# Graph attention layer with per-destination softmax, output projection and residual

A Trainium2 kernel in raw Bass, and a series of changes to it. Each change is traced through the code, then its result is given.

`node_pass` normalises and projects the nodes into `q_tab` and `v_tab`, and `edge_pass` then walks 13 chunks of 128 edge positions per partition, eight units to a chunk. TensorE forms keys and picks destination queries with one-hot matmuls, GPSIMD gathers source queries, and VectorE reduces the products to `logits`. About one chunk behind, ScalarE and VectorE run each unit v through `stage`, `running_max`, `exps`, `running_sums` and `take_sums`; the last writes three of 24 running maxima and sums per kind into one of the two halves of `rows`. `store` sends finished chunks from `rows` to `state` on the Activation queue, with `rows_ready` counting units (plus one for the initial memset) and `rows_out` gaining 16 per DMA. `finish_runs` mends rows of `state` with carried values, and `out_pass` gathers the state at each node's last edge, projects it and adds the residual.

## The inputs

The reference program's inputs, by name, type and shape:

~~~text
x: float32 [12500, 128]
src: int32 [212500]
dst: int32 [212500]
edge_attr_128: float32 [212500, 128]
edge_weight1: float32 [212500, 1]
L0_gnn_Wq: float32 [128, 128]
L0_gnn_bq: float32 [128]
L0_gnn_Wk: float32 [128, 128]
L0_gnn_bk: float32 [128]
L0_gnn_Wv: float32 [128, 128]
L0_gnn_bv: float32 [128]
L0_gnn_Wo: float32 [128, 128]
L0_gnn_bo: float32 [128]
L0_gnn_lam: float32 []
~~~

## The kernel

This version passes the check below. Parts that the changes do not touch are left out, as marked.

~~~python
from contextlib import ExitStack
import concourse.bass as bass
from concourse import mybir
ALU = mybir.AluOpType
ACT = mybir.ActivationFunctionType
AX_X = mybir.AxisListType.X
F32 = mybir.dt.float32
I32 = mybir.dt.int32
BF16 = mybir.dt.bfloat16
P = 128
N, E, F = 12500, 212500, 128
H, D = 8, 16
SCALE = 1.0 / D ** 0.5
EPS = 1e-5
SLOPE = 0.1
NT = -(-N // P)
NPAD = P * NT
HALF = NT // 14
NSTEP = NT // HALF
NCH = -(-E // (P * P))
T = NCH * P
EPAD = P * T
SUP = 16
NSUP = P // SUP
GRP = 4
NG = SUP // GRP
CH = 3 * H
CPS = CH // NSUP
W1 = P + 1
ROW = 3 * CH
BIG = 2.0 ** 100
NN = NT + 1
NCOL = NCH * NSUP
LB = 11
NB = NN // LB
TINY = 2.0 ** -63
assert NCOL >= NN and NB * LB == NN and NB % 2
def need(eng, sem, n):
    if not isinstance(n, int) or n > 0:
        eng.wait_ge(sem, n)
def gnn_kernel(nc, x, idx, dst_rows, dst_prev, dst_first, ea, dist, wqvT, bqv, wkT, bk, woT, bo, lam, ident_in,
               iota_in, square_in, out):
    q_tab = nc.dram_tensor("q_tab", (NPAD + P, F), F32, kind="Internal").ap()
    near_tab = nc.dram_tensor("near_tab", (3, EPAD), BF16, kind="Internal").ap()
    v_tab = nc.dram_tensor("v_tab", (NPAD, F), F32, kind="Internal").ap()
    state = nc.dram_tensor("state", (EPAD, ROW), F32, kind="Internal").ap()
# ... lines 47 to 51 left out
    with ExitStack() as ctx:
        def sb(name, shape, dt=F32):
            return ctx.enter_context(nc.sbuf_tensor(name, shape, dt))
        def sem(name):
            return ctx.enter_context(nc.semaphore(name))
# ... lines 57 to 76 left out
def node_pass(nc, env):
# ... lines 78 to 82 left out
    NLOAD = 9
    with ExitStack() as ctx:
        def sb(name, shape, dt=F32):
            return ctx.enter_context(nc.sbuf_tensor(name, shape, dt))
        def psum(name, shape):
            return ctx.enter_context(nc.psum_tensor(name, shape, F32))
        def sem(name):
            return ctx.enter_context(nc.semaphore(name))
# ... lines 91 to 156 left out
        def _(sp):
            sp.dma_start(dst_i[:, 0, :], dst_rows.rearrange("(p c) i -> p (c i)", p=P)).then_inc(dst_in, 16)
            sp.dma_start(dst_i[:, 1, :], dst_prev).then_inc(dst_in, 16)
            sp.dma_start(first_i[:, :], dst_first[:, 0:T].to_broadcast([P, T])).then_inc(first_in, 16)
            sp.dma_start(ident[:, :], env["ident_in"]).then_inc(consts, 16)
            sp.dma_start(nid[:, :], env["iota_in"]).then_inc(consts, 16)
            sp.dma_start(wqv_sb[:, :], env["wqvT"]).then_inc(consts, 16)
            sp.dma_start(bqv_sb[:, :], env["bqv"].to_broadcast([P, 2 * F])).then_inc(consts, 16)
            sp.dma_start(wk_sb[:, :], env["wkT"]).then_inc(consts, 16)
            sp.dma_start(bk_f[:, :], env["bk"]).then_inc(consts, 16)
            sp.dma_start(square_sb[:, :], env["square_in"]).then_inc(consts, 16)
            sp.dma_start(lam_sb[:, :], env["lam"].to_broadcast([P, 1])).then_inc(consts, 16)
            sp.dma_start(dist_sb[:, :], env["dist"]).then_inc(consts, 16)
            def step_pair(w):
                for b in range(2):
                    k = 2 * w + b
                    need(sp, h_ready, k - 1)
                    sp.dma_start(xs[:, b, :, :], x_v[:, bass.ds(k * HALF * F, HALF * F)]).then_inc(x_in[b], 16)
            def store_pair(w):
                for b in range(2):
                    k = 2 * w + b
                    sp.wait_ge(qv_copied, k + 1)
                    sp.dma_start(q_v[:, bass.ds(k * HALF * F, HALF * F)], qs[:, b, :, :]).then_inc(q_out[b], 16)
                    sp.dma_start(v_v[:, bass.ds(k * HALF * F, HALF * F)], vs[:, b, :, :]).then_inc(q_out[b], 16)
            step_pair(0)
            with sp.Fori(1, NSTEP // 2) as w:
                step_pair(w)
                store_pair(w - 1)
            store_pair(NSTEP // 2 - 1)
            sp.wait_ge(bk_ready, 1)
            for j in range(3):
                for g in range(GRP):
                    sp.dma_start(bk3_sb[j:j + 1, g * F:(g + 1) * F], bk_parts[:, j, :]).then_inc(bk_out, 16)
            sp.wait_ge(zeros_ready, 1)
            sp.dma_start(q_tab[NPAD:NPAD + P, :], zeros[:, :]).then_inc(bk_out, 16)
            sp.wait_ge(near_ready, 3)
            for j in range(3):
                sp.dma_start(near_tab[j:j + 1, :].rearrange("o (p t) -> (o p) t", p=P), near[:, j, :]
                             ).then_inc(near_out, 16)
            sp.wait_ge(near_out, 48)
            sp.wait_ge(bk_out, 16 * (3 * GRP + 1))
            for b in range(2):
                sp.wait_ge(q_out[b], 32 * (NSTEP // 2))
            sp.wait_ge(consts, 16 * NLOAD)
        @block.scalar
        def _(act):
            def node_step(k, b):
                act.wait_ge(mv_ready, k + 1)
                nc.scalar.activation(sd[:, b, :], mv[:, b, :, 1], ACT.Sqrt, bias=eps_sb[:, 0:1]).then_inc(sd_ready, 1)
                act.wait_ge(nmr_ready, k + 1)
                for j in range(HALF):
                    h = nc.scalar.activation(hb[:, b, j, :], xs[:, b, j, :], ACT.Relu, bias=nmr[:, b, j:j + 1],
                                             scale=rstd[:, b, j:j + 1])
                h.then_inc(h_ready, 1)
                act.wait_ge(hT_ready, k + 1)
                nc.scalar.copy(hT[:, b, :, :], hT_ps[:, 0:HALF, :]).then_inc(hT_copied, 1)
            act.wait_ge(made, 2)
            with act.Fori(0, NSTEP // 2) as w:
                for b in range(2):
                    node_step(2 * w + b, b)
            act.wait_ge(clipped_ready, 1)
            nc.scalar.activation(lnd[:, :], clipped[:, :], ACT.Ln).then_inc(ln_ready, 1)
            act.wait_ge(ln_ready, 1)
            nc.scalar.activation(power[:, :], lnd[:, :], ACT.Exp, scale=lam_sb[:, 0:1]).then_inc(power_ready, 1)
        @block.tensor
        def _(pe):
            def node_step(k, b):
                pe.wait_ge(h_ready, k + 1)
                need(pe, hT_copied, k)
                for j in range(HALF):
                    t = nc.tensor.transpose(hT_ps[:, j, :], hb[:, b, j, :], ident[:, :])
                t.then_inc(hT_ready, 1)
                pe.wait_ge(hT_copied, k + 1)
                need(pe, qv_copied, k)
                for j in range(HALF):
                    m = nc.tensor.matmul(qv_ps[:, j, :], hT[:, b, j, :], wqv_sb[:, :], start=True, stop=True)
                m.then_inc(qv_ready, 1)
            pe.wait_ge(consts, 16 * NLOAD)
            node_step(0, 0)
            node_step(1, 1)
            with pe.Fori(1, NSTEP // 2) as w:
                for b in range(2):
                    node_step(2 * w + b, b)
        @block.vector
        def _(dve):
# ... lines 242 to 244 left out
            def normalise(k, b):
                dve.wait_ge(sd_ready, k + 1)
                nc.vector.reciprocal(rstd[:, b, :], sd[:, b, :]).then_inc(rstd_ready, 1)
                dve.wait_ge(rstd_ready, k + 1)
                nc.vector.scalar_tensor_tensor(out=nmr[:, b, :], in0=mv[:, b, :, 0], scalar=-1.0, in1=rstd[:, b, :],
                                               op0=ALU.mult, op1=ALU.mult).then_inc(nmr_ready, 1)
            def node_stats(k, w, b):
                dve.wait_ge(x_in[b], 16 * (w + 1))
                for j in range(HALF):
                    s = nc.vector.bn_stats(stats[:, b, j, :], xs[:, b, j, :])
                s.then_inc(stat_step, 1)
                dve.wait_ge(stat_step, k + 1)
                dve.sem_inc(dve_turns, 1)
                for j in range(HALF):
                    a = nc.vector.bn_aggr(mv[:, b, j, :], stats[:, b, j, :])
                a.then_inc(mv_ready, 1)
            def take_qv(k, w, b):
                dve.wait_ge(qv_ready, k + 1)
                need(dve, q_out[b], 32 * w)
                for o, c0 in ((qs, 0), (vs, F)):
                    c = nc.vector.tensor_tensor(o[:, b, :, :], qv_ps[:, 0:HALF, c0:c0 + F],
                                                bqv_sb[:, None, c0:c0 + F].to_broadcast([P, HALF, F]), ALU.add)
                c.then_inc(qv_copied, 1)
            def pair(w):
                for b in range(2):
                    k = 2 * w + b
                    node_stats(k, w, b)
                    normalise(k, b)
                    take_qv(k, w, b)
            dve.wait_ge(first_in, 16)
            nc.vector.tensor_copy(first_f[:, :], first_i[:, :]).then_inc(step, 1)
            dve.wait_ge(consts, 16 * NLOAD)
            nc.vector.tensor_scalar(nidh[:, :], nid[:, 0:NCOL], 0.5, None, ALU.add).then_inc(step, 1)
            dve.wait_ge(dst_in, 32)
            nc.vector.tensor_copy(dst_f[:, :], dst_i[:, 0, :]).then_inc(step, 1)
# ... lines 280 to 297 left out
            nc.vector.scalar_tensor_tensor(out=whole_pen[:, :], in0=nfirst[:, 2:3], scalar=BIG, in1=cont_pen[:, :],
                                           op0=ALU.mult, op1=ALU.add).then_inc(step, 1)
            nc.vector.tensor_tensor(nfirst[:, 3:4], nfirst[:, 0:1], nid[:, NCOL:NCOL + 1], ALU.add).then_inc(step, 1)
            dve.wait_ge(step, 14)
            nc.vector.tensor_copy(fix_i[:, :], nfirst[:, 3:4]).then_inc(step, 1)
            pair(0)
            with dve.Fori(1, NSTEP // 2) as w:
                pair(w)
            nc.vector.tensor_copy(bk_parts[:, 0, :], bk_f[:, :]).then_inc(step, 1)
# ... lines 307 to 315 left out
            nc.vector.tensor_tensor(rel[:, :].rearrange("p (c i) -> p c i", i=P),
                                    dst_f[:, :].rearrange("p (c i) -> p c i", i=P),
                                    dst_f[:, ::P].unsqueeze(2).to_broadcast([P, NCH, P]), ALU.subtract
                                    ).then_inc(step, 1)
            dve.wait_ge(step, 20)
# ... lines 321 to 335 left out
def edge_pass(nc, env, rows):
    ident, wk_sb, bk3_sb, ones3_sb, square_sb, first_f, nid, nidh = (env[k] for k in (
        "ident", "wk_sb", "bk3_sb", "ones3_sb", "square_sb", "first_f", "nid", "nidh"))
    pen, att, last_i, has = (env[k] for k in ("pen", "att", "last_i", "has"))
    q_tab, idx, ea, state_v, near_tab, dst_rows = (env[k] for k in (
        "q_tab", "idx", "ea", "state_v", "near_tab", "dst_rows"))
    dst_first = env["dst_first"]
    near_v = near_tab.rearrange("j (p t) -> j p t", p=P)
    with ExitStack() as ctx:
        def sb(name, shape, dt=F32):
            return ctx.enter_context(nc.sbuf_tensor(name, shape, dt))
        def psum(name, shape):
            return ctx.enter_context(nc.psum_tensor(name, shape, F32))
        def sem(name):
            return ctx.enter_context(nc.semaphore(name))
        ea_sb = sb("ea_sb", [P, 2, SUP * P])
        bases = sb("bases", [1, 2, P], I32)
        idx_sb = sb("idx_sb", [P, 2, SUP], I32)
        near_sb = sb("near_sb", [5, 2, SUP * P], BF16)
        window = sb("window", [P, NG, GRP, F])
        onehot = sb("onehot", [P, 2, GRP * P])
# ... lines 357 to 365 left out
        sign_out = sb("sign_out", [P, T], BF16)
        signs = sb("signs", [P, NCOL])
        tile_f = sb("tile_f", [P, NN])
        tile_i = sb("tile_i", [P, NN], I32)
# ... lines 370 to 398 left out
        sums_ready = sem("sums_ready")
        rows_ready = sem("rows_ready")
        rows_out = sem("rows_out")
        ones_ready = sem("ones_ready")
        pool_turns = sem("pool_turns1")
# ... lines 404 to 408 left out
        le_ready = sem("le_ready")
        print("SBUF left", nc.sbuf_bytes_remaining() if callable(nc.sbuf_bytes_remaining) else nc.sbuf_bytes_remaining)
        block = ctx.enter_context(nc.Block())
        def over_chunks(eng, pair):
            for c in range(3):
                pair(c, 0)
                with eng.Fori(1, NSUP // 2) as h:
                    pair(c, h)
            with eng.Fori(3, NCH) as c:
                pair(c, 0)
                with eng.Fori(1, NSUP // 2) as h:
                    pair(c, h)
        def scanned(c, h, b):
            if isinstance(c, int) and isinstance(h, int) and (c - 1) * NSUP + 2 * h + b < 1:
                return None
            return None if isinstance(c, int) and c == 0 else (c - 1) * NSUP + 2 * h + b - 1
        @block.sync
        def _(sp):
            def load_bases(c):
                sp.dma_start(bases[0:1, bass.ds(c % 2, 1), :].rearrange("p a n -> p (a n)"),
                             dst_first[:, bass.ds(c * P, P)]).then_inc(bases_in, 16)
            def pair(c, h):
                if isinstance(h, int):
                    sp.wait_ge(bases_in, 16 * (c + 1))
                    if not isinstance(c, int) or c > 0:
                        load_bases(c + 1)
                for b in range(2):
                    u = c * NSUP + 2 * h + b
                    need(sp, prods_ready, NG * (u - 1))
                    sp.dma_start(idx_sb[:, b, :], idx[bass.ds(u, 1), :, :].rearrange("a p n -> (a p) n")
                                 ).then_inc(idx_in[b], 16)
                    sp.dma_start(near_sb[0:3, b, :].rearrange("j (r i) -> j r i", r=SUP),
                                 near_v[:, bass.ds((2 * h + b) * SUP, SUP), bass.ds(c * P, P)]
                                 ).then_inc(near_in[b], 16)
                    sp.dma_start(ea_sb[:, b, :], ea[bass.ds(u, 1), :, :].rearrange("a p n -> (a p) n")
                                 ).then_inc(ea_in[b], 16)
                    for g in range(NG):
                        _, base = nc.values_load_multi_w_load_instructions(
                            bases[0:1, bass.ds(c % 2, 1), bass.ds((2 * h + b) * SUP + g * GRP, GRP)].rearrange(
                                "p a n -> p (a n)"), engines=(mybir.EngineType.SP,),
                            min_val=0, max_val=N, skip_runtime_bounds_check_because="dst is a node's number")
                        need(sp, prods_ready, NG * (u - 1) + g + 1)
                        for j in range(GRP):
                            sp.dma_start(window[:, g, j, :], q_tab[bass.ds(base[j], P), :]
                                         ).then_inc(window_in[g], 16)
            sp.wait_ge(ones_ready, 1)
            load_bases(0)
            sp.wait_ge(bases_in, 16)
            load_bases(1)
            over_chunks(sp, pair)
            sp.wait_ge(bases_in, 16 * (NCH + 1))
        @block.gpsimd
        def _(pool):
            def pair(c, h):
                for b in range(2):
                    w = c * (NSUP // 2) + h
                    u = 2 * w + b
                    pool.wait_ge(idx_in[b], 16 * (w + 1))
                    for g in range(NG):
                        need(pool, prods_ready, NG * (u - 1) + g + 1)
                        pool.sem_inc(pool_turns, 1)
                        for j in range(GRP):
                            pool.indirect_dma_start(
                                out=qpair[:, g, 0, j * F:(j + 1) * F], out_offset=None, in_=q_tab,
                                in_offset=bass.IndirectOffsetOnAxis(
                                    ap=idx_sb[:, b, g * GRP + j:g * GRP + j + 1], axis=0)
                            ).then_inc(q_in[g], 16)
            over_chunks(pool, pair)
            def batch(m, b):
                pool.wait_ge(batch_ready, m + 1)
                pool.sem_inc(pool_turns, 1)
                for j in range(LB):
                    pool.indirect_dma_start(out=rows_i[:, b, j * P:(j + 1) * P], out_offset=None, in_=dst_rows,
                                            in_offset=bass.IndirectOffsetOnAxis(ap=tile_b[:, b, j:j + 1], axis=0)
                                            ).then_inc(rows_in[b], 16)
            with pool.Fori(0, NB // 2) as m:
                batch(2 * m, 0)
                batch(2 * m + 1, 1)
            batch(NB - 1, 0)
        @block.tensor
        def _(pe):
            def squares(n, w, b, g):
                if g == 0:
                    pe.wait_ge(near_in[b], 16 * (w + 1))
                need(pe, onehot_ready, n - 1)
                nc.tensor.matmul(sq_ps[:, g % 2, :], square_sb[:, :], near_sb[:, b, g * GRP * P:(g + 1) * GRP * P],
                                 start=True, stop=True).then_inc(squares_ready, 1)
            def keys(n, w, b, g):
                if g == 0:
                    pe.wait_ge(ea_in[b], 16 * (w + 1))
                need(pe, prods_ready, n - 1)
                nc.tensor.matmul(k_ps[:, g % 2, :], ones3_sb[:, :], bk3_sb[:, :], start=True, stop=False,
                                 skip_group_check=True)
                for j in range(GRP):
                    t = g * GRP + j
                    m = nc.tensor.matmul(k_ps[:, g % 2, j * F:(j + 1) * F], ea_sb[:, b, t * P:(t + 1) * P],
                                         wk_sb[:, :], start=False, stop=True, skip_group_check=True)
                m.then_inc(k_ready, 1)
            def pick(n, u, g):
                pe.wait_ge(window_in[g], 16 * GRP * (u + 1))
                need(pe, qd_copied, n - 1)
                pe.wait_ge(onehot_ready, n + 1)
                for j in range(GRP):
                    m = nc.tensor.matmul(qd_ps[:, g % 2, j * F:(j + 1) * F], onehot[:, g % 2, j * P:(j + 1) * P],
                                         window[:, g, j, :], start=True, stop=True)
                m.then_inc(qd_ready, 1)
            def turn(v):
                pe.wait_ge(staged_ready, v + 1)
                for j in range(CPS):
                    t = nc.tensor.transpose(t_ps[:, j, :], staged[:, j, :], ident[:, :])
                t.then_inc(turned, 1)
            def pair(c, h):
                for b in range(2):
                    w = c * (NSUP // 2) + h
                    u = 2 * w + b
                    n = NG * u
                    squares(n, w, b, 0)
                    for g in range(NG):
                        if g + 1 < NG:
                            squares(n + g + 1, w, b, g + 1)
                        keys(n + g, w, b, g)
                        pick(n + g, u, g)
                        if g == 0 and scanned(c, h, b) is not None:
                            turn(scanned(c, h, b))
            over_chunks(pe, pair)
            with pe.Fori(NCOL - NSUP - 1, NCOL) as v:
                turn(v)
        @block.scalar
        def _(act):
            def pick_mask(n, g):
                act.wait_ge(squares_ready, n + 1)
                need(act, qd_ready, n - 1)
                nc.scalar.activation(onehot[:, g % 2, :], sq_ps[:, g % 2, :], ACT.Relu, bias=1.0, scale=-1.0
                                     ).then_inc(onehot_ready, 1)
            def take_qd(n, u, g):
                act.wait_ge(qd_ready, n + 1)
                need(act, prods_ready, n - NG + 1)
                nc.scalar.copy(qpair[:, g, 1, :], qd_ps[:, g % 2, :]).then_inc(qd_copied, 1)
            def count_tiles(u):
                need(act, signs_ready, u)
                nc.scalar.activation(sign_out[:, :], first_f[:, :], ACT.Sign, bias=nidh[:, bass.ds(u, 1)],
                                     scale=-1.0, accum_out=signs[:, bass.ds(u, 1)]).then_inc(signs_ready, 1)
            def stage(v):
                c, s = v // NSUP, v % NSUP
                act.wait_ge(logits_ready, NG * NSUP * (c + 1))
                nc.scalar.copy(staged[:, :, :],
                               logits[:, bass.ds(c % 2, 1), bass.ds(s * CPS, CPS), :].rearrange(
                                   "p a c i -> p (a c) i")).then_inc(staged_ready, 1)
                nc.scalar.copy(pen3[:, :, 1:W1],
                               pen[:, None, bass.ds(c * P, P)].to_broadcast([P, CPS, P]))
                act.wait_ge(rows_ready, v + 1)
                nc.scalar.copy(terms[:, 1:4, :, 0:1].rearrange("p k c o -> p k (c o)"),
                               rows[:, bass.ds((c + 1) % 2, 1), P - 1, :].rearrange("p a (k c) -> p (a k) c", k=3)[
                                   :, :, bass.ds(s * CPS, CPS)])
            def take_turned(v):
                act.wait_ge(turned, v + 1)
                nc.scalar.copy(terms[:, 1, :, 1:W1], t_ps[:, 0:CPS, :]).then_inc(terms_ready, 1)
            def exps(v):
                act.wait_ge(diffs_ready, v + 1)
                nc.scalar.activation(terms[:, 0:3:2, :, 1:W1], diffs[:, :, :, :], ACT.Exp, scale=SCALE
                                     ).then_inc(exps_ready, 1)
            def take_sums(v):
                c, s = v // NSUP, v % NSUP
                act.wait_ge(sums_ready, v + 1)
                nc.scalar.copy(
                    rows[:, bass.ds(c % 2, 1), :, :].rearrange("p a i (k c) -> p (a k) c i", k=3)[
                        :, :, bass.ds(s * CPS, CPS), :],
                    sums[:, :, :, 1:W1]).then_inc(rows_ready, 1)
            def pair(c, h):
                for b in range(2):
                    u = c * NSUP + 2 * h + b
                    v = scanned(c, h, b)
                    n = NG * u
                    pick_mask(n, 0)
                    pick_mask(n + 1, 1)
                    if v is not None:
                        stage(v)
                    take_qd(n, u, 0)
                    if v is not None:
                        take_turned(v)
                    pick_mask(n + 2, 2)
                    take_qd(n + 1, u, 1)
                    if v is not None:
                        exps(v)
                    pick_mask(n + 3, 3)
                    take_qd(n + 2, u, 2)
                    count_tiles(u)
                    take_qd(n + 3, u, 3)
                    if v is not None:
                        take_sums(v)
                        if isinstance(h, int) and b == 0:
                            store(c - 2)
            def store(c):
                act.wait_ge(rows_ready, NSUP * (c + 1) + 1)
                need(act, rows_out, 16 * c)
                act.dma_start(state_v[:, bass.ds(c * P * ROW, P * ROW)],
                              rows[:, bass.ds(c % 2, 1), :, :].rearrange("p a i r -> p (a i r)")
                              ).then_inc(rows_out, 16)
            def unit(v):
                stage(v)
                take_turned(v)
                exps(v)
                take_sums(v)
            act.wait_ge(ones_ready, 3)
            over_chunks(act, pair)
            unit(NCOL - NSUP - 1)
            store(NCH - 2)
            with act.Fori(NCOL - NSUP, NCOL) as v:
                unit(v)
            store(NCH - 1)
            act.wait_ge(rows_out, 16 * NCH)
        @block.vector
        def _(dve):
            nc.vector.memset(near_sb[:, :, :], 1.0).then_inc(ones_ready, 1)
            nc.vector.memset(rows[:, 1, P - 1, 0:CH], -BIG)
            nc.vector.memset(rows[:, 1, P - 1, CH:ROW], 0.0).then_inc(rows_ready, 1)
            nc.vector.memset(pen3[:, :, 0:1], -BIG).then_inc(ones_ready, 1)
            nc.vector.memset(terms[:, 0, :, 0:1], 0.0).then_inc(ones_ready, 1)
            def products(c, h, b, g):
                u = c * NSUP + 2 * h + b
                n = NG * u + g
                dve.wait_ge(q_in[g], 16 * GRP * (u + 1))
                need(dve, logits_ready, n - 1)
                dve.wait_ge(k_ready, n + 1)
                dve.wait_ge(qd_copied, n + 1)
                nc.vector.tensor_tensor(prod[:, g % 2, 0:2, :],
                                        k_ps[:, g % 2, :].unsqueeze(1).to_broadcast([P, 2, GRP * F]),
                                        qpair[:, g, :, :], ALU.mult)
                nc.vector.tensor_tensor(prod[:, g % 2, 2, :], qpair[:, g, 0, :], qpair[:, g, 1, :], ALU.mult
                                        ).then_inc(prods_ready, 1)
            def logits_of(c, h, b, g):
                dve.wait_ge(prods_ready, NG * (c * NSUP + 2 * h + b) + g + 1)
                if isinstance(h, int) and h + b + g == 0 and (not isinstance(c, int) or c > 1):
                    dve.wait_ge(staged_ready, NSUP * (c - 1))
                o = logits[:, bass.ds(c % 2, 1), :, bass.ds((2 * h + b) * SUP + g * GRP, GRP)].rearrange(
                    "p o (a c) r -> p (o a) r c", a=3)
                nc.vector.tensor_reduce(o, prod[:, g % 2, :, :].rearrange("p a (r c d) -> p a r c d", r=GRP, d=D),
                                        AX_X, ALU.add).then_inc(logits_ready, 1)
            def running_max(v):
                dve.wait_ge(rows_ready, v + 1)
                dve.wait_ge(terms_ready, v + 1)
                nc.vector.tensor_tensor_scan(sums[:, 0, :, :].rearrange("p c i -> p (c i)"),
                                             pen3[:, :, :].rearrange("p c i -> p (c i)"),
                                             terms[:, 1, :, :].rearrange("p c i -> p (c i)"), -BIG, ALU.add, ALU.max
                                             ).then_inc(max_ready, 1)
                dve.wait_ge(max_ready, v + 1)
                nc.vector.tensor_tensor(shifted[:, :, :], sums[:, 0, :, 0:P], pen3[:, :, 1:W1], ALU.add
                                        ).then_inc(shift_ready, 1)
                nc.vector.tensor_tensor(diffs[:, 1, :, :], terms[:, 1, :, 1:W1], sums[:, 0, :, 1:W1], ALU.subtract)
                dve.wait_ge(shift_ready, v + 1)
                nc.vector.tensor_tensor(diffs[:, 0, :, :], shifted[:, :, :], sums[:, 0, :, 1:W1], ALU.subtract
                                        ).then_inc(diffs_ready, 1)
            def running_sums(v):
                dve.wait_ge(exps_ready, v + 1)
                nc.vector.tensor_tensor(terms[:, 3, :, 1:W1], terms[:, 2, :, 1:W1],
                                        att[:, None, bass.ds(v // NSUP * P, P)].to_broadcast([P, CPS, P]), ALU.mult
                                        ).then_inc(weighted_ready, 1)
                dve.wait_ge(weighted_ready, v + 1)
# ... lines 667 to 672 left out
            def pair(c, h):
                for b in range(2):
                    v = scanned(c, h, b)
                    for g in range(NG):
# ... lines 677 to 679 left out
                        elif b > 0:
                            logits_of(c, h, b - 1, NG - 1)
                        if v is not None and g == 0:
                            running_max(v)
                        if v is not None and g == 2:
                            running_sums(v)
                logits_of(c, h, 1, NG - 1)
            over_chunks(dve, pair)
            dve.wait_ge(signs_ready, NCOL)
            nc.vector.tensor_scalar(last_f[:, :], signs[:, 0:NN], 0.5, T // 2 - 1.0, ALU.mult, ALU.add
                                    ).then_inc(step, 1)
# ... lines 691 to 695 left out
            def hand_over(m, b):
                nc.vector.tensor_copy(tile_b[:, b, :], tile_i[:, bass.ds(m * LB, LB)]).then_inc(batch_ready, 1)
            hand_over(0, 0)
            hand_over(1, 1)
            with dve.Fori(NCOL - NSUP - 1, NCOL) as v:
                running_max(v)
                running_sums(v)
            le = prod[:, 0, 0:3, :].rearrange("p a n -> p (a n)")[:, 0:LB * P].rearrange("p (l i) -> p l i", i=P)
            def count(m, b, done):
                dve.wait_ge(rows_in[b], done)
                need(dve, rows_used, m)
                nc.vector.tensor_tensor(le, rows_i[:, b, :].rearrange("p (l i) -> p l i", i=P),
                                        nid[:, bass.ds(m * LB, LB)].unsqueeze(2).to_broadcast([P, LB, P]), ALU.is_le
                                        ).then_inc(le_ready, 1)
                dve.wait_ge(le_ready, m + 1)
                nc.vector.tensor_reduce(cnt[:, bass.ds(m * LB, LB)], le, AX_X, ALU.add).then_inc(rows_used, 1)
            def two_counts(m):
                for b in range(2):
                    count(2 * m + b, b, 16 * LB * (m + 1))
                    hand_over(2 * m + b + 2, b)
            dve.wait_ge(logits_ready, NG * NCOL)
            two_counts(0)
            with dve.Fori(1, NB // 2 - 1) as m:
                two_counts(m)
            count(NB - 3, 0, 16 * LB * (NB // 2))
# ... lines 721 to 729 left out
def finish_runs(nc, env, rows):
    ident, fix_i, whole_pen, cont_pen, state = (env[k] for k in (
        "ident", "fix_i", "whole_pen", "cont_pen", "state"))
    with ExitStack() as ctx:
        def sb(name, shape, dt=F32):
            return ctx.enter_context(nc.sbuf_tensor(name, shape, dt))
        def psum(name, shape):
            return ctx.enter_context(nc.psum_tensor(name, shape, F32))
        def sem(name):
            return ctx.enter_context(nc.semaphore(name))
# ... lines 740 to 750 left out
        cfac = sb("cfac", [P, 2, CH])
        part = sb("part", [P, 2, 2, CH])
        fixed = sb("fixed", [P, 3, CH])
        ends_ps = psum("ends_ps", [P, 2, 4, P])
# ... lines 755 to 769 left out
        def _(pool):
            pool.indirect_dma_start(out=fix[:, :, :].rearrange("p k c -> p (k c)"), out_offset=None, in_=state,
                                    in_offset=bass.IndirectOffsetOnAxis(ap=fix_i[:, 0:1], axis=0)
                                    ).then_inc(fix_in, 16)
            pool.wait_ge(fixed_ready, 1)
            pool.indirect_dma_start(out=state, out_offset=bass.IndirectOffsetOnAxis(ap=fix_i[:, 0:1], axis=0),
                                    in_=fixed[:, :, :].rearrange("p k c -> p (k c)"), in_offset=None
                                    ).then_inc(fix_out, 16)
            pool.wait_ge(fix_out, 16)
        @block.tensor
        def _(pe):
            for k in range(3):
                nc.tensor.transpose(ends_ps[0:CH, 0, k, :], rows[:, (NCH - 1) % 2, P - 1, k * CH:(k + 1) * CH], ident[:, :])
            pe.wait_ge(pens_ready, 2)
            nc.tensor.transpose(ends_ps[0:CH, 1, 0, :], pens[:, 0, :], ident[:, :])
            nc.tensor.transpose(ends_ps[0:CH, 1, 1, :], pens[:, 1, :], ident[:, :]).then_inc(ends_turned, 1)
            pe.wait_ge(carry_ready, 3)
            for k in range(3):
                t = nc.tensor.transpose(carry_ps[:, k, 0:CH], carry_t[:, k, :], ident[0:CH, 0:CH])
            t.then_inc(carry_turned, 1)
        @block.scalar
        def _(act):
            act.wait_ge(diff_ready, 1)
            nc.scalar.activation(fac[:, :, :], diff[:, :, :], ACT.Exp, scale=SCALE).then_inc(fac_ready, 1)
            act.wait_ge(cdiff_ready, 1)
            nc.scalar.activation(cfac[:, :, :], cdiff[:, :, :], ACT.Exp, scale=SCALE).then_inc(cfac_ready, 1)
        @block.vector
        def _(dve):
# ... lines 798 to 836 left out
            for k in range(2):
                nc.vector.tensor_tensor(part[:, k, 0, :], carry[:, 1 + k, :], cfac[:, 0, :], ALU.mult)
                m = nc.vector.tensor_tensor(part[:, k, 1, :], fix[:, 1 + k, :], cfac[:, 1, :], ALU.mult)
            m.then_inc(dve_step, 1)
            dve.wait_ge(dve_step, 8)
            nc.vector.tensor_copy(fixed[:, 0, :], best[:, :])
            nc.vector.tensor_tensor(fixed[:, 1:3, :], part[:, :, 0, :], part[:, :, 1, :], ALU.add
                                    ).then_inc(fixed_ready, 1)
def out_pass(nc, env):
    ident, last_i, has, state, x_v, v_v, out_v = (env[k] for k in (
        "ident", "last_i", "has", "state", "x_v", "v_v", "out_v"))
    with ExitStack() as ctx:
        def sb(name, shape, dt=F32):
            return ctx.enter_context(nc.sbuf_tensor(name, shape, dt))
        def psum(name, shape):
            return ctx.enter_context(nc.psum_tensor(name, shape, F32))
        def sem(name):
            return ctx.enter_context(nc.semaphore(name))
# ... lines 855 to 887 left out
        def _(sp):
            def load(w):
                for b in range(2):
                    k = 2 * w + b
                    need(sp, res_ready, k - 1)
                    sp.dma_start(xs[:, b, :, :], x_v[:, bass.ds(k * HALF * F, HALF * F)]).then_inc(in_sem[b], 16)
                    sp.dma_start(vs[:, b, :, :], v_v[:, bass.ds(k * HALF * F, HALF * F)]).then_inc(in_sem[b], 16)
            sp.dma_start(wo_sb[:, :], env["woT"]).then_inc(wo_in, 16)
            sp.dma_start(bo_sb[:, :], env["bo"].to_broadcast([P, F])).then_inc(wo_in, 16)
            load(0)
            with sp.Fori(1, NSTEP // 2) as w:
                load(w)
        @block.gpsimd
        def _(pool):
            with pool.Fori(0, NSTEP // 2) as w:
                for b in range(2):
                    pool.wait_ge(batch_ready, 2 * w + b + 1)
                    pool.sem_inc(pool_turns, 1)
                    for j in range(HALF):
                        pool.indirect_dma_start(out=st[:, b, j, :, :].rearrange("p k c -> p (k c)"), out_offset=None,
                                                in_=state,
                                                in_offset=bass.IndirectOffsetOnAxis(ap=last_b[:, b, j:j + 1], axis=0)
                                                ).then_inc(st_in[b], 16)
        @block.tensor
        def _(pe):
            def turn(k, b):
                pe.wait_ge(hv_ready, k + 1)
                for j in range(HALF):
                    t = nc.tensor.transpose(hT_ps[:, b, j, :], hv[:, b, j, :], ident[:, :])
                t.then_inc(hvT_ready, 1)
            def project(k, b):
                pe.wait_ge(hvT_copied, k + 1)
                need(pe, z_step, k - 1)
                for j in range(HALF):
                    m = nc.tensor.matmul(z_ps[:, b, j, :], hvT[:, b, j, :], wo_sb[:, :], start=True, stop=True)
                m.then_inc(z_ready, 1)
            pe.wait_ge(wo_in, 32)
            turn(0, 0)
            project(0, 0)
            turn(1, 1)
            project(1, 1)
            with pe.Fori(1, NSTEP // 2) as w:
                for b in range(2):
                    turn(2 * w + b, b)
                    project(2 * w + b, b)
        @block.scalar
        def _(act):
            def copy(k, b):
                act.wait_ge(hvT_ready, k + 1)
                nc.scalar.copy(hvT[:, b, :, :], hT_ps[:, b, 0:HALF, :]).then_inc(hvT_copied, 1)
            def store(k, b):
                act.wait_ge(res_ready, k + 1)
                act.dma_start(out_v[:, bass.ds(k * HALF * F, HALF * F)], res[:, b, :, :]).then_inc(res_out[b], 16)
            copy(0, 0)
            copy(1, 1)
            store(0, 0)
            with act.Fori(1, NSTEP // 2) as w:
                copy(2 * w, 0)
                store(2 * w - 1, 1)
                copy(2 * w + 1, 1)
                store(2 * w, 0)
            store(NSTEP - 1, 1)
            for b in range(2):
                act.wait_ge(res_out[b], 16 * (NSTEP // 2))
        @block.vector
        def _(dve):
            def hand_over(k, b):
                nc.vector.tensor_copy(last_b[:, b, :], last_i[:, bass.ds(k * HALF + 1, HALF)]
                                      ).then_inc(batch_ready, 1)
            def scores(k, w, b):
# ... lines 958 to 966 left out
                nc.vector.tensor_tensor(score_m[:, :, :], score[:, :, :],
                                        has[:, bass.ds(k * HALF, HALF)].unsqueeze(2).to_broadcast([P, HALF, H]),
                                        ALU.mult).then_inc(step[3], 1)
                dve.wait_ge(step[3], k + 1)
# ... lines 971 to 976 left out
            def finish(k, w, b):
                dve.wait_ge(z_ready, k + 1)
                nc.vector.tensor_tensor(z[:, :, :], z_ps[:, b, 0:HALF, :],
                                        bo_sb[:, None, :].to_broadcast([P, HALF, F]), ALU.add).then_inc(z_step, 1)
                dve.wait_ge(z_step, k + 1)
                nc.vector.scalar_tensor_tensor(out=y[:, :, :], in0=z[:, :, :], scalar=SLOPE, in1=z[:, :, :],
                                               op0=ALU.mult, op1=ALU.max).then_inc(y_step, 1)
                dve.wait_ge(y_step, k + 1)
                need(dve, res_out[b], 16 * w)
                nc.vector.tensor_tensor(res[:, b, :, :], y[:, :, :], xs[:, b, :, :], ALU.add).then_inc(res_ready, 1)
            dve.wait_ge(wo_in, 32)
# ... lines 988 to 993 left out
            finish(0, 0, 0)
            with dve.Fori(1, NSTEP // 2 - 1) as w:
                scores(2 * w, w, 0)
                hand_over(2 * w + 2, 0)
# ... lines 998 to 1006 left out
def kernel(**inputs):
    import ml_dtypes
    import numpy as np
    import concourse.bacc as bacc
    from concourse.bass_utils import run_bass_kernel_spmd
    def padded(a, rows, value):
        tail = np.full((rows - a.shape[0],) + a.shape[1:], value, a.dtype)
        return np.concatenate([a, tail])
    g = {k: np.asarray(v) for k, v in inputs.items()}
# ... lines 1016 to 1019 left out
    def by_tile(a):
        return a.reshape(NSUP, SUP, NCH, P).transpose(2, 0, 3, 1).reshape(NCH * NSUP, P, SUP)
    ea = padded(g["edge_attr_128"], EPAD, 0).reshape(NSUP, SUP, NCH, P, F).transpose(2, 0, 4, 1, 3)
    arrays = {
        "x": padded(g["x"], NPAD, 0),
        "idx": by_tile(src),
        "dst_rows": dst.reshape(P * NCH, P),
        "dst_prev": before.reshape(P, T),
        "dst_first": padded(dst[::P].reshape(P, NCH).T.reshape(NCH * P), (NCH + 2) * P, N).reshape(1, (NCH + 2) * P),
        "ea": ea.reshape(NCH * NSUP, F, SUP * P),
        "dist": padded(g["edge_weight1"], EPAD, 1).reshape(P, T),
        "wqvT": np.concatenate([g["L0_gnn_Wq"].T, g["L0_gnn_Wv"].T], axis=1),
# ... lines 1032 to 1037 left out
        "ident": np.eye(P, dtype=np.float32),
        "iota": np.concatenate([np.arange(P)[:, None] * NT + np.arange(-1, NCOL - 1)[None, :],
                                np.arange(P)[:, None] * T - 1], axis=1).astype(np.float32),
        "square": np.stack([one, one, -2 * one * at, at * at // 256 * 256, at * at % 256]).astype(ml_dtypes.bfloat16),
# ... lines 1042 to 1044 left out
    for name, a in arrays.items():
        a = np.ascontiguousarray(a)
        feeds[f"in_{name}"] = a
        args.append(nc.dram_tensor(f"in_{name}", a.shape, mybir.dt.from_np(a.dtype), kind="ExternalInput").ap())
    args.append(nc.dram_tensor("out_0", (NPAD, F), F32, kind="ExternalOutput").ap())
# ... lines 1050 to 1053 left out
~~~

## The check

Each version is built for the chip and then run in the instruction-level simulator with its race detector on. The run must end, and the outputs must be finite and agree with the reference within bounds. A version can fail by a data race (a PSUM bank conflict among them), a semaphore race, a deadlock, NaN or inf, wrong values, a read of memory that it has not written, or a refusal by the build. The simulator fills memory that was never written with NaN and refuses most reads of bytes that still belong to an earlier tile.

## Change 1, to the kernel above

~~~diff
--- before.py
+++ after.py
@@ -595,28 +595,35 @@
                     count_tiles(u)
                     take_qd(n + 3, u, 3)
                     if v is not None:
-                        take_sums(v)
-                        if isinstance(h, int) and b == 0:
-                            store(c - 2)
-            def store(c):
+                        if not isinstance(c, int) or c > 2 or (c == 2 and (not isinstance(h, int) or b > 0)):
+                            need(act, rows_out, 16 * (v - NSUP))
+                            take_sums(v)
+                            store(v - NSUP)
+                        else:
+                            take_sums(v)
+            def store(m):
+                c, part = m // NSUP, m % NSUP
                 act.wait_ge(rows_ready, NSUP * (c + 1) + 1)
-                need(act, rows_out, 16 * c)
-                act.dma_start(state_v[:, bass.ds(c * P * ROW, P * ROW)],
-                              rows[:, bass.ds(c % 2, 1), :, :].rearrange("p a i r -> p (a i r)")
+                need(act, rows_out, 16 * m)
+                act.dma_start(state_v[:, bass.ds((c * P + part * SUP) * ROW, SUP * ROW)],
+                              rows[:, bass.ds(c % 2, 1), bass.ds(part * SUP, SUP), :].rearrange("p a i r -> p (a i r)")
                               ).then_inc(rows_out, 16)
             def unit(v):
                 stage(v)
                 take_turned(v)
                 exps(v)
+                act.wait_ge(rows_out, 16 * (v - NSUP))
                 take_sums(v)
             act.wait_ge(ones_ready, 3)
             over_chunks(act, pair)
-            unit(NCOL - NSUP - 1)
-            store(NCH - 2)
-            with act.Fori(NCOL - NSUP, NCOL) as v:
+            with act.Fori(NCOL - NSUP - 1, NCOL) as v:
                 unit(v)
-            store(NCH - 1)
-            act.wait_ge(rows_out, 16 * NCH)
+                store(v - NSUP)
+            act.wait_ge(rows_ready, NCOL + 1)
+            act.wait_ge(rows_out, 16 * (NCOL - NSUP))
+            act.dma_start(state_v[:, (NCH - 1) * P * ROW:NCH * P * ROW],
+                          rows[:, (NCH - 1) % 2, :, :].rearrange("p i r -> p (i r)")).then_inc(rows_out, 16)
+            act.wait_ge(rows_out, 16 * (NCOL - NSUP + 1))
         @block.vector
         def _(dve):
             nc.vector.memset(near_sb[:, :, :], 1.0).then_inc(ones_ready, 1)
~~~

The change replaces the single store of each chunk of `rows` by `NSUP` slices, each sent after a `take_sums` of the following chunk, with the last chunk stored whole. Two things are to be checked: whether `take_sums` overwrites a half of `rows` only after every slice of the chunk held there has landed, and whether each `rows_out` wait names a count that the stores already issued can reach.

`take_sums(v)` writes one column group, at all 128 positions, of half `c % 2` of `rows`. With k = `v // NSUP`, that half last held chunk k-2, which leaves as slices 8k-16 to 8k-9. Ahead of the copy stands a wait for `16 * (v - NSUP)`, by `need` in `pair` and by `act.wait_ge` in `unit`. As v is at least 8k, the count takes in slices 0 to 8k-9, so all eight have landed. Chunks 0 and 1 overwrite no stored data. A slice spans every column group, and `store` waits for the whole chunk on `rows_ready`.

`store(v - NSUP)` follows `take_sums(v)`, so v-8 slices precede unit v, and each wait asks for exactly their full sum. `over_chunks` ends at v = 94 with 87 slices, 1392, the count that unit 95 needs. Units up to 103 bring 96 slices, 1536, which is `16 * (NCOL - NSUP)`. The whole store of chunk 12 makes 1552, the final wait. No count can be met by a later DMA, and none is out of reach.

Verdict: it passes the check.

Result: the version passed the check.

## Change 2, to the kernel above

~~~diff
--- before.py
+++ after.py
@@ -567,9 +567,10 @@
                 act.wait_ge(diffs_ready, v + 1)
                 nc.scalar.activation(terms[:, 0:3:2, :, 1:W1], diffs[:, :, :, :], ACT.Exp, scale=SCALE
                                      ).then_inc(exps_ready, 1)
-            def take_sums(v):
+            def take_sums(v, stored=0):
                 c, s = v // NSUP, v % NSUP
                 act.wait_ge(sums_ready, v + 1)
+                need(act, rows_out, 16 * stored)
                 nc.scalar.copy(
                     rows[:, bass.ds(c % 2, 1), :, :].rearrange("p a i (k c) -> p (a k) c i", k=3)[
                         :, :, bass.ds(s * CPS, CPS), :],
@@ -595,7 +596,8 @@
                     count_tiles(u)
                     take_qd(n + 3, u, 3)
                     if v is not None:
-                        take_sums(v)
+                        first = isinstance(h, int) and b == 1 and not isinstance(c, int)
+                        take_sums(v, c - 2 if first and (not isinstance(c, int) or c > 2) else 0)
                         if isinstance(h, int) and b == 0:
                             store(c - 2)
             def store(c):
@@ -604,16 +606,17 @@
                 act.dma_start(state_v[:, bass.ds(c * P * ROW, P * ROW)],
                               rows[:, bass.ds(c % 2, 1), :, :].rearrange("p a i r -> p (a i r)")
                               ).then_inc(rows_out, 16)
-            def unit(v):
+            def unit(v, stored=0):
                 stage(v)
                 take_turned(v)
                 exps(v)
-                take_sums(v)
+                take_sums(v, stored)
             act.wait_ge(ones_ready, 3)
             over_chunks(act, pair)
             unit(NCOL - NSUP - 1)
             store(NCH - 2)
-            with act.Fori(NCOL - NSUP, NCOL) as v:
+            unit(NCOL - NSUP, NCH - 2)
+            with act.Fori(NCOL - NSUP + 1, NCOL) as v:
                 unit(v)
             store(NCH - 1)
             act.wait_ge(rows_out, 16 * NCH)
~~~

The change gives `take_sums` an optional wait on `rows_out`, used at the first unit of a chunk, and peels one `unit` out of the final loop. Two things are to be checked: whether the count `c - 2` covers the store that last read the half of `rows` about to be written, and whether the peeled `unit` and the shortened `act.Fori` still run every `v` once and in order.

In `eng.Fori(3, NCH)`, at h = 0 and b = 1, v is 8(c-1), the first unit of chunk c-1. The last store to read its half of `rows` was `store(c - 3)`, and `16 * (c - 2)` is the sum of stores 0 to c-3. One unit earlier `store(c - 2)` was issued, and its own `need(act, rows_out, 16 * c)`, with c-2 as argument, held it until that same sum was in. So the count is complete before the newer store adds anything, and it stands for landed stores. Chunks 0 and 1 fill their halves for the first time, and later units of a chunk follow its first on the same engine.

`over_chunks` ends at v = 94. Then come `unit(95)`, where `stored` is 0 and `need` emits nothing, `store(11)`, `unit(96, 11)`, and the loop from 97 to 103: each v once, in order. Unit 96 writes half 0, which `store(10)`, the eleventh store, was the last store to read, and 176 is its count. `store(11)` had already waited for 176. `store(12)` waits for 192, and 208 closes thirteen stores.

Verdict: it passes the check.

Result: the version passed the check.

## Change 3, on top of change 2

~~~diff
--- before.py
+++ after.py
@@ -602,7 +602,6 @@
                             store(c - 2)
             def store(c):
                 act.wait_ge(rows_ready, NSUP * (c + 1) + 1)
-                need(act, rows_out, 16 * c)
                 act.dma_start(state_v[:, bass.ds(c * P * ROW, P * ROW)],
                               rows[:, bass.ds(c % 2, 1), :, :].rearrange("p a i r -> p (a i r)")
                               ).then_inc(rows_out, 16)
~~~

The change removes from `store` its wait on `rows_out`, leaving the waits inside `take_sums` and the final one. Two things are to be checked: whether `rows_out` reaching `16 * (c - 2)` in `take_sums` can only mean that the earlier stores have all landed, and whether every write into a half of `rows` still follows the end of the store that reads it.

At c = 2, `store(0)` is issued. At c = 3 with b = 0, `take_sums(15)` runs and `store(1)` follows, whose only remaining wait is `rows_ready` at 17. The next unit, b = 1, calls `take_sums(16, 1)`, which waits for `rows_out` at 16. Two DMAs may then be in flight on that one semaphore, each adding 16 through increments of separate engines. The Trainium skill's page "DMA: Bandwidth & Descriptors" says that a newer DMA's early completions can fill the count of an older one: eight engines done with both stores give 16 while eight still owe `store(0)`. In the version it starts from, `store(1)` was not issued before 16 was reached. Now the wait can be met by either store.

Unit 16 writes chunk 2 into half 0 of `rows`, the half that `store(0)` reads. `rows_ready` and `sums_ready` count compute steps, not stores, so the ambiguous wait is the only thing ordering this write. Later trips and `unit(NCOL - NSUP, NCH - 2)`, with twelve stores issued and 176 awaited, share the fault. The c = 3 wait is the first semaphore race.

Verdict: it fails with a semaphore race.

Result: the version failed with a semaphore race.

~~~text
SemaphoreRace: Activation (I-8995) waits for semaphore $160 rows_out >= 16, which can be met by Activation (I-5979) (incremented it to 16) and also by Activation (I-6327) (incremented it to 32): on hardware the wait may pass after either.
~~~

## Change 4, on top of change 2

~~~diff
--- before.py
+++ after.py
@@ -602,7 +602,6 @@
                             store(c - 2)
             def store(c):
                 act.wait_ge(rows_ready, NSUP * (c + 1) + 1)
-                need(act, rows_out, 16 * c)
                 act.dma_start(state_v[:, bass.ds(c * P * ROW, P * ROW)],
                               rows[:, bass.ds(c % 2, 1), :, :].rearrange("p a i r -> p (a i r)")
                               ).then_inc(rows_out, 16)
@@ -610,7 +609,7 @@
                 stage(v)
                 take_turned(v)
                 exps(v)
-                take_sums(v, stored)
+                take_sums(v)
             act.wait_ge(ones_ready, 3)
             over_chunks(act, pair)
             unit(NCOL - NSUP - 1)
~~~

The change removes the `rows_out` wait from `store` and stops `unit` from passing `stored` on to `take_sums`. Two things are to be checked: whether the last chunk's `take_sums` calls are still ordered after the store that reads the same half of `rows`, and whether each remaining `rows_out` wait identifies completed stores when more than one may be in flight.

`unit(NCOL - NSUP, NCH - 2)` still passes 11, but `unit` now calls `take_sums(v)`, so `stored` is 0 there and `need` emits nothing. Unit 96 writes chunk 12 into half 0 of `rows`, which `store(10)` reads. The last `rows_out` wait ahead of it is the one at c = 12, for 160, while `store(10)` brings the eleventh 16. `store(11)` no longer waits for 176 either. This write is therefore unordered after that read, a fault of its own.

An earlier one is met first, in the loop. At c = 3, `store(1)` is issued behind `store(0)` with a wait on `rows_ready` alone, and the next unit's `take_sums(16, 1)` waits for `rows_out` at 16. Both stores may be in flight, and each adds its 16 engine by engine. By the Trainium skill's page "DMA: Bandwidth & Descriptors", such a wait can pass on a mixture of the two. So 16 does not identify `store(0)`, whose half unit 16 overwrites. That ambiguous wait comes 80 units before unit 96, and the version fails there with a semaphore race.

Verdict: it fails with a semaphore race.

Result: the version failed with a semaphore race.

~~~text
SemaphoreRace: Activation (I-8994) waits for semaphore $160 rows_out >= 16, which can be met by Activation (I-5979) (incremented it to 16) and also by Activation (I-6327) (incremented it to 32): on hardware the wait may pass after either.
~~~

## Change 5, on top of change 1

~~~diff
--- before.py
+++ after.py
@@ -604,7 +604,6 @@
             def store(m):
                 c, part = m // NSUP, m % NSUP
                 act.wait_ge(rows_ready, NSUP * (c + 1) + 1)
-                need(act, rows_out, 16 * m)
                 act.dma_start(state_v[:, bass.ds((c * P + part * SUP) * ROW, SUP * ROW)],
                               rows[:, bass.ds(c % 2, 1), bass.ds(part * SUP, SUP), :].rearrange("p a i r -> p (a i r)")
                               ).then_inc(rows_out, 16)
~~~

The change removes from `store` its wait for `rows_out` to reach `16 * m` before a slice is sent. Two things are to be checked: whether the waits ahead of `take_sums` in `pair` and `unit` ensure that every earlier slice has landed when `store` issues the next, and whether the final store of the last chunk is issued only after all slices have been counted on `rows_out`.

In `pair` the order is `need(act, rows_out, 16 * (v - NSUP))`, `take_sums(v)`, `store(v - NSUP)`. Inside `store`, m is v-8, so the removed wait named the count that Activation has already awaited one call earlier. In the tail, `unit` holds `act.wait_ge(rows_out, 16 * (v - NSUP))`, and `store(v - NSUP)` follows it. No other DMA on `rows_out` lies between wait and store. Slice 0, at v = 8, has no predecessor; unit 9 waits for 16 with one slice issued, and unit v waits for the sum of all v-8 issued. One slice at most is in flight, so no count mixes two. At v = 8k the wait covers slices up to 8k-9, the last of the chunk whose half is overwritten.

The tail loop runs v from 95 to 103 and sends slices 87 to 95. Behind it, `act.wait_ge(rows_out, 16 * (NCOL - NSUP))` asks for 1536, the sum of all 96 slices, and `act.wait_ge(rows_ready, NCOL + 1)` asks for 105, all 104 units plus the memset. Chunk 12 is issued after both, and Activation's final wait is for 1552.

Verdict: it passes the check.

Result: the version passed the check.
